# A change to a kernel

A Trainium2 kernel in raw Bass for eight cores. Each change is traced through the code before it is run; then its result is given, and at the end why.

## The inputs

From the reference program:

~~~python
kernel_name = 'mk_perceiver_d1_seqx_r4_063c63'
~~~

The reference program's inputs, by name, type and shape, before any split over the cores:

~~~text
x: float32 [4, 256, 256]
ctx_1024: float32 [4, 4096, 256]
mask_BxS2_bf0: bool [4, 4096]
L0_xattn_Wq: float32 [256, 256]
L0_xattn_bq: float32 [256]
L0_xattn_Wkv: float32 [256, 512]
L0_xattn_bkv: float32 [512]
L0_xattn_Wout: float32 [256, 256]
L0_xattn_bout: float32 [256]
L0_attn_Wq: float32 [256, 256]
L0_attn_Wk: float32 [256, 256]
L0_attn_Wv: float32 [256, 256]
L0_attn_Wo: float32 [256, 256]
L0_attn_W_gamma: float32 [16]
L0_attn_b_gamma: float32 [16]
L0_attn_W_lambda: float32 [16]
L0_attn_b_lambda: float32 [16]
L0_ffn_gate_w: float32 [8, 256]
L0_ffn_wg: float32 [8, 128, 256]
L0_ffn_wu: float32 [8, 128, 256]
L0_ffn_wd: float32 [8, 256, 128]
L0_ffn_sg: float32 [128, 256]
L0_ffn_su: float32 [128, 256]
L0_ffn_sd: float32 [256, 128]
~~~

## The kernel

This version passes the check below. Parts that the changes do not touch are left out, as marked.

~~~python
from contextlib import ExitStack
import numpy as np
import concourse.bass as bass
import concourse.mybir as mybir
F32 = mybir.dt.float32
F32R = mybir.dt.float32r
BF16 = mybir.dt.bfloat16
U8 = mybir.dt.uint8
ALU = mybir.AluOpType
ACT = mybir.ActivationFunctionType
AX = mybir.AxisListType
CORES = 8
P = 128
B, T, D = 4, 256, 256
S = 4096
H, HD = 16, 16
NC = D // P
NQ = T // P
OWN = 1
CH = 512
NCH = S // CH
KT = S // P
HP = P // HD
PAIRS = H // 2
HALF = S // 2
STEPS_PAIR = 16
STEPS = PAIRS * STEPS_PAIR
BLOCKS = 2 * NQ * NCH
ROW = 64
AUX = 3
USED = AUX + 3 * HD
K_PARTS = (0, 0, 1)
Q_PARTS = (0, 1, 0)
SLOTS = 6
PROBS = 4
RAW = 2
PARTS = 4
LAG = 2
LOWS = 4
SCALE = HD ** -0.5
LN_EPS = 1e-5
NORM_EPS2 = 1e-24
E, F = 8, 128
GROUPS = E // 2
HPB = 4
KS = D + H
SPLIT_PASSES = [(w, t, c) for c in range(NC) for w, t in ((0, 0), (0, 1), (1, 0))]
FIRST_PIECES = [(0, 0, 2), (0, 2, 4), (1, 0, 4), (0, 4, 6), (0, 6, 7), (0, 7, 8), (1, 4, 6), (1, 6, 8)]
CB = 2 * NQ
BEHIND_KEYS = {(6, 0): 1, (6, 1): 1}
WOVEN = 2
TRAIL = {(6, 0): 2, (6, 1): 2, (7, 0): 2}
PRE_UNITS = 2 * (NCH - 3) * WOVEN + sum(BEHIND_KEYS.values()) + sum(TRAIL.values())
LOOP = (
    "WsSSWSsPSWSsPPWSSsPPWSsPPWSsPSWSsPPWSSsPWSPsSWSPsX",
    "WPsSSWPPSsWSPPsSWSPPSWsSPPWSSTPWSsPPWSSsPPWSsPSWSPsX",
    "WPsSSWPPsSWPPsSWSPsSWSsPPWSSsPPWSTPSWSsPPWSSsPPWSsSPWX",
    "sPSWSsPPSWSsPPWSPsSWSPPSWsSPPSWSsPPSWSsPPWSSTPWSsPX",
    "WPsSSWPPsSWPPsSWSsPSWSsPPSWSsPPWSSsPPWSTSPWSsPSWSPsX",
    "WPPSSWsPPSWSsPPSWsSPPWSSsPPWSTSPWSsPSWPSsSWPPPWSsSPWX",
    "sPSWSsPPSWSsPPWSSsPWSsPSWSsPPWSsPPSWSsPPWSsSPWSPPSDX",
    "PTSSPPSDSPPSTSDSPPPSSPPSOSPPSSPPSUSSPPPPP",
)
def make_units():
    units, order = [], []
    first = [p * BLOCKS + b for p, c0, c1 in FIRST_PIECES for b in range(CB * c0, CB * c1)]
    for g in first[0:2 * PRE_UNITS:2]:
        units.append((g, 2))
    left = first[2 * PRE_UNITS:] + list(range(2 * BLOCKS, PAIRS * BLOCKS))
    assert left == list(range(left[0], PAIRS * BLOCKS))
    at, count = left[0], {k: 0 for k in "SPTXDOU"}
    for what in "".join(LOOP):
        if what in "Ws":
            n = 2 if what == "W" and at + 1 < PAIRS * BLOCKS else 1
            order.append(("unit", len(units)))
            units.append((at, n))
            at += n
            continue
        if what == "T":
            order.append(("unit", len(units)))
            units.append(("turn", count["T"]))
        else:
            order.append((what, count[what]))
        count[what] += 1
    assert at == PAIRS * BLOCKS and count == {"S": STEPS, "P": STEPS, "T": PAIRS - 1, "X": PAIRS - 1, "D": 3, "O": 1, "U": 1}
    return units, order
UNITS, ORDER = make_units()
LAST_UNIT = {p: max(n for n, u in enumerate(UNITS) if u[0] != "turn" and u[0] // BLOCKS <= p < (u[0] + u[1]) / BLOCKS) for p in range(PAIRS)}
LAST_BLOCKS = LAST_UNIT[PAIRS - 1]
TURN_UNIT = {u[1]: n for n, u in enumerate(UNITS) if u[0] == "turn"}
PIECE_START = {p * BLOCKS + CB * c0: f"piece{p}_{c0}" for p, c0, _ in FIRST_PIECES}
WARM = {"first": 26, "acc": 3, "x1": 2, "x1T": 2, "gates": 9, "scan": 1, "mix": 4, "ln3": 7, "copy": 3}
def build(nc, x, ctxT_in, mask, carry_in, Wq, Wk, Wv, Wout, wlast_in, cols_in, rows_all, AqT, AkT, AvT, AoT, gateT, guT, downT, out):
    with ExitStack() as top:
        sems = {}
        def sem(name):
            if name not in sems:
                sems[name] = top.enter_context(nc.semaphore(name))
            return sems[name]
        def sb(name, shape, dt=F32, scope=top):
            return scope.enter_context(nc.sbuf_tensor(name, shape, dt))
        ps = top.enter_context(nc.psum_tensor("ps", [P, 8, 512], F32))
        q_parts = nc.dram_tensor("q_parts", (2, D, T), F32)
        x_sb = sb("x_sb", [P, NQ, D])
        ident = sb("ident", [P, P])
        identb = sb("identb", [P, P], BF16)
        stats = sb("stats", [P, NQ, 6])
        mv = sb("mv", [P, NQ, 2])
        veps = sb("veps", [P, NQ])
        rstd = sb("rstd", [P, NQ])
        newt = sb("newt", [P, NQ])
        mhalf = sb("mhalf", [P, NQ])
        cols = sb("cols", [P, 2 * NC + 3])
        bk_col, bq_col = cols[:, 0:NC], cols[:, NC:2 * NC]
        half_rows, not_first = cols[:, 2 * NC:2 * NC + 2], cols[:, 2 * NC + 2:2 * NC + 3]
        zerob = sb("zerob", [P, P], BF16)
        scratch = ExitStack()
        q_high = sb("q_high", [P, NC, T], F32R, scope=scratch)
        scratch.close()
        o_un = sb("o_un", [P, 512])[:, 0:(H - 2) * NQ * (HD + 1)].rearrange("p (h q c) -> p h q c", h=H - 2, q=NQ)
        carry = sb("carry", [H, 1])
        bc = sb("bc", [P, 2 * D + 4 * H])
        bv_bc, bout_bc = bc[:, 0:D], bc[:, D:2 * D]
        gl_bc = bc[:, 2 * D:2 * D + 4 * H].rearrange("p (i h) -> p i h", i=4)
        scrap = sb("scrap", [P, 1])
        scratch = ExitStack()
        sxn = sb("sxn", [P, NQ, D], scope=scratch)
        scratch.close()
        wout_sb = sb("wout_sb", [P, NC, D])
        scratch = ExitStack()
        q_low = sb("q_low", [P, NC, T], F32R, scope=scratch)
        scratch.close()
        accS = sb("accS", [P, T])
        mean_of = sb("mean_of", [P, P])
        sb("behind_q_low", [P, P])
        region = ExitStack()
        ctx_high = [sb(f"ctx_high{i}", [P, NC, CH], F32R, scope=region) for i in range(PARTS)]
        ctx_low = [sb(f"ctx_low{i}", [P, NC, CH], F32R, scope=region) for i in range(PARTS)]
        region.close()
        late = ExitStack()
        third = [sb(f"kslot{4 + i}", [P, HALF], F32R, scope=late) for i in range(2)]
        aqT = sb("aqT", [P, NC, D], scope=late)
        akx = sb("akx", [P, NC, KS], scope=late)
        avT = sb("avT", [P, NC, D], scope=late)
        aoT = sb("aoT", [P, NC, D], scope=late)
        starts = sb("starts", [P, HPB, P], scope=late)
        block_mask = sb("block_mask", [P, HP, HD], scope=late)
        spread = sb("spread", [H, H, HD], scope=late)
        wlast = sb("wlast", [P, 2, D + 2], scope=late)
        late.close()
        sb("region", [P, 2 * PARTS * NC * CH])
        keys = ExitStack()
        kp0 = sb("kp0", [P, 2, S], F32R, scope=keys)
        keys.close()
        last = ExitStack()
        gu = sb("gu", [P, NC, GROUPS * 512 + 256], scope=last)
        wd = sb("wd", [P, E + 1, D], scope=last)
        ao_pad = sb("ao_pad", [P, HPB, D], scope=last)
        gT = sb("gT", [P, NC, E], scope=last)
        lower = sb("lower", [P, E, E], scope=last)
        zeros = sb("zeros", [H, P], scope=last)
        last.close()
        sb("keys", [P, 2 * S])
        loop = ExitStack()
        scratch = ExitStack()
        wk = [sb(f"wk_{n}", [P, NC, D], F32R, scope=scratch) for n in ("high", "low")]
        wv = [sb(f"wv_{n}", [P, NC, D], F32R, scope=scratch) for n in ("high", "low")]
        scratch.close()
        late_p = [sb(f"pT{i}", [P, 4, T], scope=loop) for i in range(2, PROBS)]
        mask_u8 = sb("mask_u8", [KT, P], U8, scope=loop)
        mrow = sb("mrow", [KT, P], scope=loop)
        kslot0 = sb("kslot0", [P, HALF], F32R, scope=loop)
        scratch = ExitStack()
        wk_sb = sb("wk_sb", [P, NC, D], scope=scratch)
        wv_sb = sb("wv_sb", [P, NC, D], scope=scratch)
        wq_sb = sb("wq_sb", [P, NC, D], scope=scratch)
        sxnT = sb("sxnT", [P, NC, T], scope=scratch)
        scratch.close()
        kslot1 = sb("kslot1", [P, HALF], F32R, scope=loop)
        kslot2 = sb("kslot2", [P, HALF], F32R, scope=loop)
        kslot3 = sb("kslot3", [P, HALF], F32R, scope=loop)
        kslot = [kslot0, kslot1, kslot2, kslot3, *third]
        qall = sb("qall", [P, PAIRS, T], F32R, scope=loop)
        pm = sb("pm", [P, PAIRS * BLOCKS], scope=loop)
        nm = sb("nm", [P, 2, 2 * NQ], scope=loop)
        mt = sb("mt", [P, 2, NQ, P], scope=loop)
        raw = ExitStack()
        ctx_raw = [sb(f"ctx_raw{i}", [P, NC, CH], scope=raw) for i in range(RAW)]
        raw.close()
        pT = [sb(f"pT{i}", [P, 4, T], scope=loop) for i in range(2)] + late_p
        keys = ExitStack()
        kp1 = sb("kp1", [P, 2, S], F32R, scope=keys)
        keys.close()
        ahead_of = ExitStack()
        on = sb("on", [P, NQ, D], scope=ahead_of)
        onT = sb("onT", [P, NC, T], scope=ahead_of)
        rden = sb("rden", [P, NQ, H - 2], scope=ahead_of)
        ahead_of.close()
        sb("keys1", [P, 2 * S], scope=loop)
        kp = [kp0, kp1]
        vall = sb("vall", [P, H, KT, HD + 1], scope=loop)
        loop.close()
        rec = ExitStack()
        rlast = sb("rlast", [P, NQ, 2], scope=rec)
        x1T = sb("x1T", [P, NC, T], scope=rec)
# ... lines 206 to 239 left out
        out_sb = sb("out_sb", [P, D], scope=rec)
        rec.close()
        block = top.enter_context(nc.Block())
        NCK = 2 * NCH
        FILL = 16 * 2 * len(K_PARTS)
        LATE = (8 + HPB) * 16
        Q_ROWS = 16 * 2 * len(Q_PARTS)
        def key_bank(c):
            return 4 if c == 1 else 2
        def unit_bank(n):
            if n < PRE_UNITS:
                return 6 if n % 2 else 4
            return 6 if UNITS[n][0] == "turn" or UNITS[n][1] == 1 and n != LAST_BLOCKS else 4
        def score_bank(s):
            return 2 - 2 * (s % 2)
        def read_ahead(n):
            return max(m for m in range(n) if unit_bank(m) == unit_bank(n)) + 1
        def half_slot(pair, half):
            return (2 * pair + half) % SLOTS
        def low_done(c):
            return (sem("ctx_low_first"), c + 1) if c < LOWS else (sem("ctx_low_rest"), c - LOWS + 1)
        def query_rows(a, r, part):
            row = ROW * a + AUX + HD * r
            return qall[row:row + HD, 2:PAIRS, :].bitcast(F32), q_parts[part].rearrange("(c a e) t -> a e c t", a=2, e=HD)[a][:, 2:PAIRS, :]
        def own_rows(pair, a, r):
            head, row = HD * (2 * pair + a), ROW * a + AUX + HD * r
            return qall[row:row + HD, pair, :].bitcast(F32), (q_high, q_low)[Q_PARTS[r]][head:head + HD, 0, :].bitcast(F32)
        @block.sync
        def _(sp):
            def second_rows():
                sp.wait_ge(sem("q_high"), 1)
                sp.wait_ge(sem("q_low"), 1)
                for a in range(2):
                    for r in range(len(Q_PARTS)):
                        sp.dma_start(*own_rows(1, a, r)).then_inc(sem("q_rows1"), 16)
            def load_chunk(c):
                if c >= RAW:
                    sp.wait_ge(*low_done(c - RAW))
                sp.dma_start(ctx_raw[c % RAW][:, :, :], ctxT_in[c]).then_inc(sem(f"ctx_loaded{c % RAW}"), 16)
            def key_rows(pair, dst, dst_lo, lo, hi, done):
                g, p0 = divmod(2 * pair, HP)
                for a in range(2):
                    for r, part in enumerate(K_PARTS):
                        row = ROW * a + AUX + HD * r
                        sp.dma_start(dst[row:row + HD, dst_lo:dst_lo + hi - lo].bitcast(F32),
                                     kp[g][p0 + a:P:HP, part, lo:hi].bitcast(F32)).then_inc(done, 16)
            def piece(pair, c0, c1):
                sp.wait_ge(sem("k_low"), NC * c1 - 1)
                key_rows(pair, kslot[half_slot(pair, c0 // 4)], c0 * CH % HALF, c0 * CH, c1 * CH, sem(f"piece{pair}_{c0}"))
            def fill(pair, half):
                i = half_slot(pair, half)
                key_rows(pair, kslot[i], 0, half * HALF, (half + 1) * HALF, sem(f"slot_filled{i}"))
            def mask_rows(half):
                sp.wait_ge(sem("slot_ones"), 2 * half + 2)
                for a in range(2):
                    sp.dma_start(kslot[half][ROW * a:ROW * a + 1, :].bitcast(F32).rearrange("o (c k) -> o c k", k=P),
                                 mrow[half * KT // 2:(half + 1) * KT // 2, :]).then_inc(sem(f"aux_rows{half}"), 16)
            def copy_aux(half, i):
                sp.wait_ge(sem(f"aux_rows{half}"), 32)
                for a in range(2):
                    sp.dma_start(kslot[i][ROW * a:ROW * a + AUX, :].bitcast(F32),
                                 kslot[half][ROW * a:ROW * a + AUX, :].bitcast(F32)).then_inc(sem(f"aux_rows{i}"), 16)
# ... lines 302 to 334 left out
            for half in range(2):
                sp.wait_ge(sem("v_proj"), 2 * (NCH - 2 + 2 * half))
                copy_aux(half, 4 + half)
                fill(2, half)
# ... lines 339 to 347 left out
                    sp.wait_ge(sem("s2_done"), STEPS_PAIR * (pair - 3) + STEPS_PAIR // 2 * (half + 1))
                    fill(pair, half)
                if pair == 4:
                    for i in range(2):
                        sp.wait_ge(sem(f"slot_filled{half_slot(2, i)}"), FILL)
                        sp.wait_ge(sem(f"slot_filled{half_slot(3, i)}"), FILL)
                    for q, c0, _ in FIRST_PIECES:
                        sp.wait_ge(sem(f"piece{q}_{c0}"), FILL)
                    sp.dma_start(gT[:, :, :], gateT.rearrange("(c p) n -> p c n", p=P)).then_inc(sem("late_loaded"), 16)
                    sp.dma_start(gu[:, :, :], guT.rearrange("(c p) n -> p c n", p=P)).then_inc(sem("late_loaded"), 16)
                    sp.dma_start(wd[:, :, :], downT.rearrange("e f d -> f e d")).then_inc(sem("late_loaded"), 16)
                    sp.wait_ge(sem("ao_padded"), 1)
                    for hh in range(HPB):
                        sp.dma_start(ao_pad[32 * hh:32 * hh + HD, :, :],
                                     AoT.rearrange("(b a r e) o -> b r e a o", a=4, r=2, e=HD)[hh // 2, hh % 2]).then_inc(sem("late_loaded"), 16)
            sp.wait_ge(sem("late_loaded"), LATE)
            sp.wait_ge(sem("out_ready"), 1)
            sp.dma_start(out, out_sb[:, :]).then_inc(sem("out_stored"), 16)
            sp.wait_ge(sem("out_stored"), 16)
        @block.gpsimd
        def _(pool):
            pool.memset(identb[:, :], 0.0).then_inc(sem("pool_const"), 1)
            pool.memset(ident[:, :], 0.0).then_inc(sem("pool_const"), 1)
            pool.memset(mhalf[:, :], -0.5).then_inc(sem("pool_const"), 1)
            pool.memset(mt[:, :, :, :], 0.0).then_inc(sem("pool_const"), 1)
            pool.memset(zerob[:, :], 0.0).then_inc(sem("pool_const"), 1)
            pool.wait_ge(sem("pool_const"), 5)
            for m in (identb, ident):
                pool.affine_select(out=m[:, :], in_=m[:, :], compare_op=ALU.not_equal, fill=1.0, base=0, pattern=[[-1, P]],
                                   channel_multiplier=1).then_inc(sem("ident_ready"), 1)
            pool.memset(mt[:, :, :, 0:P:ROW], 1.0).then_inc(sem("mt_ones"), 1)
            def slot_ones(half):
                for a in range(2):
                    pool.memset(kslot[half][ROW * a:ROW * a + AUX, :].bitcast(F32), 1.0).then_inc(sem("slot_ones"), 1)
                    pool.wait_ge(sem("slot_ones"), 2 * half + a + 1)
            pool.wait_ge(sem("mt_ones"), 1)
            slot_ones(0)
            pool.wait_ge(sem("q_zero"), 1)
            for a in range(2):
                pool.memset(qall[ROW * a:ROW * a + 1, :, :].bitcast(F32), 1.0).then_inc(sem("q_ones"), 1)
            pool.wait_ge(sem("q_ones"), 2)
            def inverse_root(name, n):
                pool.wait_ge(sem(name + "_var"), 1)
                pool.tensor_tensor(rstd[:, 0:n], veps[:, 0:n], mhalf[:, 0:n], ALU.pow).then_inc(sem(name + "_root"), 1)
            def split_low(c):
                pool.wait_ge(sem("ctx_highs"), c + 1)
                if c >= PARTS:
                    pool.wait_ge(sem("v_proj"), 2 * (c - PARTS + 1))
                pool.tensor_tensor(ctx_low[c % PARTS][:, :, :], ctx_raw[c % RAW][:, :, :], ctx_high[c % PARTS][:, :, :].bitcast(F32),
                                   ALU.subtract).then_inc(sem("ctx_low_rest"), 1)
            inverse_root("ln1", NQ)
            pool.wait_ge(sem("wv_high"), 1)
            pool.tensor_tensor(wv[1][:, :, :], wv_sb[:, :, :], wv[0][:, :, :].bitcast(F32), ALU.subtract).then_inc(sem("wv_low"), 1)
            pool.memset(vall[:, :, :, HD], 1.0).then_inc(sem("v_ones"), 1)
            split_low(4)
            pool.wait_ge(sem("q_proj"), NC)
            slot_ones(1)
            split_low(5)
            split_low(6)
            split_low(7)
            def split_max(pair):
                par = pair % 2
                part = sem("mt_parts")
                pool.wait_ge(sem("nm_ready"), pair + 1)
                if pair == 0:
                    pool.wait_ge(sem("mt_ones"), 1)
                if pair >= 2:
                    pool.wait_ge(sem("mt_turned"), pair - 1)
                highs, lows = mt[:, par, :, 1:P:ROW], mt[:, par, :, 2:P:ROW]
                own = nm[:, par, :].rearrange("p (q a) -> p q a", q=NQ)
                pool.tensor_copy(highs.bitcast(F32R), own).then_inc(part, 1)
                pool.wait_ge(part, 2 * pair + 1)
                pool.tensor_tensor(lows, own, highs, ALU.subtract).then_inc(part, 1)
            def constants():
                made = sem("made")
                for m, v in ((spread, 0.0), (starts, 0.0), (block_mask, 1.0)):
                    pool.memset(m[:, :, :], v).then_inc(made, 1)
                pool.memset(mean_of[:, :], 1.0 / D).then_inc(made, 1)
                pool.wait_ge(made, 4)
                pool.affine_select(out=spread[:, :, :], in_=spread[:, :, :], compare_op=ALU.not_equal, fill=1.0, base=0,
                                   pattern=[[-1, H], [0, HD]], channel_multiplier=1).then_inc(made, 1)
                pool.affine_select(out=starts[:, :, :], in_=starts[:, :, :], compare_op=ALU.not_equal, fill=1.0, base=0,
                                   pattern=[[0, HPB], [-1, P]], channel_multiplier=1).then_inc(made, 1)
                pool.affine_select(out=block_mask[:, :, :], in_=block_mask[:, :, :], compare_op=ALU.is_ge, fill=0.0, base=0,
                                   pattern=[[-HD, HP], [0, HD]], channel_multiplier=1).then_inc(made, 1)
                pool.wait_ge(made, 7)
                pool.affine_select(out=block_mask[:, :, :], in_=block_mask[:, :, :], compare_op=ALU.is_ge, fill=0.0, base=HD - 1,
                                   pattern=[[HD, HP], [0, HD]], channel_multiplier=-1).then_inc(sem("consts"), 1)
                pool.wait_ge(sem("bc_loaded"), 32)
                pool.wait_ge(sem("ln1_normed"), NQ)
                pool.tensor_tensor(x_sb[:, :, :], x_sb[:, :, :], bout_bc.unsqueeze(1).broadcast_to([P, NQ, D]),
                                   ALU.add).then_inc(sem("xb_ready"), 1)
                for i, by in ((0, -1.0 / HD), (1, -1.0), (2, 1.0 / HD)):
                    pool.tensor_scalar(gl_bc[:, i, :], gl_bc[:, i, :], by, 1.0, ALU.mult, ALU.mult).then_inc(sem("gates_scaled"), 1)
            def last_constants():
                for i in range(2):
                    pool.wait_ge(sem(f"slot_filled{half_slot(2, i)}"), FILL)
                    pool.wait_ge(sem(f"slot_filled{half_slot(3, i)}"), FILL)
                for q, c0, _ in FIRST_PIECES:
                    pool.wait_ge(sem(f"piece{q}_{c0}"), FILL)
                pool.memset(zeros[:, :], 0.0).then_inc(sem("last_made"), 1)
                pool.memset(lower[:, :, :], 1.0).then_inc(sem("last_made"), 1)
                pool.wait_ge(sem("last_made"), 2)
                pool.affine_select(out=lower[:, :, :], in_=lower[:, :, :], compare_op=ALU.is_gt, fill=0.0, base=0,
                                   pattern=[[1, E], [-1, E]], channel_multiplier=0).then_inc(sem("consts"), 1)
                pool.wait_ge(sem("consts"), 2)
                pool.memset(ao_pad[:, :, :], 0.0).then_inc(sem("ao_padded"), 1)
            for pair in range(PAIRS):
                split_max(pair)
                if pair == 1:
                    pool.wait_ge(sem("v_evacuated"), NCK)
                    constants()
                if pair == 3:
                    last_constants()
            inverse_root("ln2", NQ)
            tok_heads = lambda t, q: t[:, q, :].rearrange("p (h e) -> p h e", h=H)
            def scale_keys(q):
                return pool.tensor_tensor(tok_heads(kk, q), tok_heads(k_sb, q),
                                          sm["kscale"][:, q * H:(q + 1) * H].unsqueeze(2).broadcast_to([P, H, HD]), ALU.mult)
            def weight(hg):
                pool.wait_ge(sem("affinity_copied"), hg + 1)
                pool.wait_ge(sem("scan_done"), hg + 1)
                pool.tensor_tensor(dec[hg][:, :, :], dec[hg][:, :, :], aff[hg][:, :, :], ALU.mult).then_inc(sem("weighted_first"), 1)
# ... lines 471 to 480 left out
        def _(pe):
            def transpose(dst, src, idt, **k):
                return pe.matmul(dst, src, idt, start=True, stop=True, is_transpose=True, **k)
            def turn_tiles(name, bank, src):
                for c in range(NC):
                    for t in range(NQ):
                        m = transpose(ps[:, bank, (c * NQ + t) * P:(c * NQ + t + 1) * P], src[:, t, c * P:(c + 1) * P], ident[:, :])
                m.then_inc(sem(name), 1)
            def keep_zero(n, bank):
                for _ in range(n):
                    m = pe.matmul(ps[:, bank, :], zerob[:, :], identb[:, :].unsqueeze(1).broadcast_to([P, 4, P]), start=True, stop=True)
                return m
            def keep_warm(n, bank):
                for _ in range(n):
                    pe.matmul(ps[:, bank, :], identb[:, :], identb[:, :].unsqueeze(1).broadcast_to([P, 4, P]), start=True, stop=True)
            def project_keys(c, g):
                if g == 0:
                    pe.wait_ge(*low_done(c))
                if c >= 2:
                    pe.wait_ge(sem("k_low"), (1 if c == 2 else 2 * c - 1) + g)
                for n, (wi, ti, dc) in enumerate(SPLIT_PASSES):
                    part = (ctx_high, ctx_low)[ti][c % PARTS]
                    m = pe.matmul(ps[:, key_bank(c) + g, :], wk[wi][:, dc, g * P:(g + 1) * P], part[:, dc, :],
                                  start=n == 0, stop=n == len(SPLIT_PASSES) - 1)
                m.then_inc(sem("k_proj"), 1)
            def project_values(c, half):
                if c == 0:
                    pe.wait_ge(sem("wv_low"), 1)
                else:
                    pe.wait_ge(sem("v_evacuated"), 2 * c - 1 + half)
                for j in range(2):
                    t = 2 * half + j
                    for n, (wi, ti, dc) in enumerate(SPLIT_PASSES):
                        part = (ctx_high, ctx_low)[ti][c % PARTS]
                        m = pe.matmul(ps[:, half, j * D:(j + 1) * D], part[:, dc, t * P:(t + 1) * P], wv[wi][:, dc, :],
                                      start=n == 0, stop=n == len(SPLIT_PASSES) - 1)
                m.then_inc(sem("v_proj"), 1)
            def project_queries(g):
                for c in range(NC):
                    m = pe.matmul(ps[:, 6 + g, 0:T], wq_sb[:, c, g * P:(g + 1) * P], sxnT[:, c, :], start=c == 0, stop=c == NC - 1)
                m.then_inc(sem("q_proj"), 1)
            def max_block(g, bank):
                pair, b = divmod(g, BLOCKS)
                kc, qt, a = b // 4, b // 2 % 2, b % 2
                rows = slice(ROW * a, ROW * a + USED)
                return pe.matmul(ps[:, bank, :], qall[rows, pair, qt * P:(qt + 1) * P],
                                 kslot[half_slot(pair, kc // 4)][rows, kc % 4 * CH:(kc % 4 + 1) * CH], start=True, stop=True)
            def unit(n):
                g0, blocks = UNITS[n]
# ... lines 530 to 537 left out
                for g in range(g0, g0 + blocks):
                    pair, b = divmod(g, BLOCKS)
                    if b == 0 and pair < 2:
                        pe.wait_ge(sem(f"q_rows{pair}"), Q_ROWS)
                    if g == 2 * BLOCKS:
                        pe.wait_ge(sem("q_rows_rest"), Q_ROWS)
                    if g in PIECE_START:
                        pe.wait_ge(sem(PIECE_START[g]), FILL)
                        pe.wait_ge(sem(f"aux_rows{half_slot(pair, b // 16)}"), 32)
                    elif pair >= 2 and b % 16 == 0:
                        i = half_slot(pair, b // 16)
                        pe.wait_ge(sem(f"slot_filled{i}"), FILL * ((pair - 2) // 3 + 1))
# ... lines 550 to 552 left out
            def turn_acc(pair, bank):
                pe.wait_ge(sem("acc_copied"), pair + 1)
                for qt in range(NQ):
                    m = transpose(ps[:, bank, qt * P:(qt + 1) * P], accS[:, qt * P:(qt + 1) * P], ident[:, :])
                m.then_inc(sem("unit_filled"), 1)
            def turn_max(pair):
                pe.wait_ge(sem("mt_parts"), 2 * pair + 2)
                if pair:
                    pe.wait_ge(sem("exp_done"), STEPS_PAIR * pair - 1)
                else:
                    pe.wait_ge(sem("k_low"), NCK)
                for qt in range(NQ):
                    m = transpose(ps[:, score_bank(STEPS_PAIR * pair), qt * P:(qt + 1) * P], mt[:, pair % 2, qt, :], ident[:, :])
                m.then_inc(sem("mt_turned"), 1)
            def scores(s):
# ... lines 568 to 574 left out
                for j in range(2):
                    kt = 2 * u + j
                    for a in range(2):
                        rows = slice(ROW * a, ROW * a + USED)
                        m = pe.matmul(ps[:, score_bank(s) + a, j * T:(j + 1) * T],
                                      kslot[half_slot(pair, kt // 16)][rows, kt % 16 * P:(kt % 16 + 1) * P], qall[rows, pair, :],
                                      start=True, stop=True)
                m.then_inc(sem("s2_done"), 1)
            def weigh(s):
                pair, u = divmod(s, STEPS_PAIR)
                pe.wait_ge(sem("exp_done"), s + 1)
                if s == 0:
                    pe.wait_ge(sem("acc_zero"), 1)
                    pe.wait_ge(sem("v_ones"), 1)
                if u == 0 and pair:
                    pe.wait_ge(sem("acc_copied"), pair)
                for i in range(4):
                    m = pe.matmul(ps[32 * i:32 * i + HD + 1, 7, 0:T], vall[:, 2 * pair + i // 2, 2 * u + i % 2, :],
                                  pT[s % PROBS][:, i, :], start=u == 0, stop=u == STEPS_PAIR - 1, tile_position=(0, 32 * i))
                m.then_inc(sem("pv_done"), 1)
            def centre(i):
                pe.wait_ge(sem("late_loaded"), LATE)
                pe.wait_ge(sem("consts"), 1)
                pe.wait_ge(sem("unit_read"), LAST_BLOCKS + 1)
                if i:
                    pe.wait_ge(sem("centred"), i)
                w = (aqT, akx, avT)[i]
                for c in range(NC):
                    m = pe.matmul(ps[:, 4, 0:D], mean_of[:, :], w[:, c, 0:D], start=c == 0, stop=c == NC - 1)
                m.then_inc(sem("drained"), 1)
            def turn_others():
                pe.wait_ge(sem("on_ready"), 1)
                turn_tiles("drained", 4, on)
            def weigh_others():
                pe.wait_ge(sem("onT_ready"), 1)
                pe.wait_ge(sem("wout_loaded"), 16)
                for t in range(NQ):
                    for c in range(NC):
                        m = pe.matmul(ps[:, 4, t * D:(t + 1) * D], onT[:, c, t * P:(t + 1) * P], wout_sb[:, c, :],
                                      start=c == 0, stop=c == NC - 1)
                m.then_inc(sem("drained"), 1)
# ... lines 616 to 632 left out
            n = 0
            for c in range(3, NCH):
                for i in range(2):
                    project_keys(c, i)
# ... lines 637 to 640 left out
                    for _ in range(WOVEN):
                        unit(n)
                        n += 1
            for c in range(NCH - LAG, NCH):
                for i in range(2):
                    project_values(c, i)
# ... lines 647 to 651 left out
            for what, i in ORDER:
                if what == "S":
                    scores(i)
                elif what == "P":
                    weigh(i)
                elif what == "unit":
                    unit(i)
                elif what == "X":
                    turn_max(i + 1)
                elif what == "D":
                    centre(i)
                elif what == "O":
                    turn_others()
                else:
# ... lines 666 to 695 left out
            def head_of(hg, hh):
                return HP * (hh // 2) + 2 * hg + hh % 2
            def decay_rows(hg):
                if hg >= 2:
                    pe.wait_ge(sem("scan_done"), hg - 1)
                for hh in range(HPB):
                    h = head_of(hg, hh)
                    m = transpose(ps[:, 6 + hg % 2, hh * P:(hh + 1) * P], rho_own[:, h:h + 1].broadcast_to([P, P]), ident[:, :])
                m.then_inc(sem("decay_rows"), 1)
# ... lines 705 to 714 left out
            for hh in range(HPB):
                for g in range(4):
                    rows = slice(32 * g, 32 * (g + 1))
                    m = pe.matmul(ps[:, g, hh * P:(hh + 1) * P], vT[rows, hh // 2, :], q_half[hh % 2][rows, hh // 2, :],
                                  start=True, stop=True, tile_position=(32 * g, 0))
# ... lines 720 to 731 left out
            def mix(hg):
                if hg < 3:
                    pe.wait_ge(sem("weighted_first"), hg + 1)
                else:
                    pe.wait_ge(sem("weighted_rest"), 1)
                if hg:
                    pe.wait_ge(sem("yT_ready"), hg)
                for hh in range(HPB):
                    h = head_of(hg, hh)
                    m = pe.matmul(ps[32 * hh:32 * hh + HD, 5, hg * P:(hg + 1) * P], kk[:, OWN, h * HD:(h + 1) * HD], dec[hg][:, hh, :],
                                  start=True, stop=True, tile_position=(0, 32 * hh))
                m.then_inc(sem("mixed"), 1)
            def y_part(hg):
                pe.wait_ge(sem("yT_ready"), hg + 1)
                if hg == 0:
                    pe.wait_ge(sem("scan_done"), 4)
                return pe.matmul(ps[:, 7, 0:D], yT[:, hg, :], ao_pad[:, hg, :], start=hg == 0, stop=hg == 3)
# ... lines 749 to 772 left out
            y_part(3).then_inc(sem("y_proj"), 1)
            keep_warm(WARM["ln3"], 6)
            pe.wait_ge(sem("ln3_centred"), 1)
            for c in range(NC):
                m = transpose(ps[:, 3, c * P:(c + 1) * P], xn3[:, c * P:(c + 1) * P], ident[:, :])
            m.then_inc(sem("x_turned"), 1)
            keep_warm(WARM["copy"], 6)
            pe.wait_ge(sem("xT_ready"), NQ + 1)
            for c in range(NC):
                m = pe.matmul(ps[:, 7, 0:E], xn3T[:, c, :], gT[:, c, :], start=c == 0, stop=c == NC - 1)
            m.then_inc(sem("logits"), 1)
            def gate_up(i):
                width = 256 if i == GROUPS else 512
                for c in range(NC):
                    m = pe.matmul(ps[:, i, 0:width], xn3T[:, c, :], gu[:, c, i * 512:i * 512 + width],
                                  start=c == 0, stop=c == NC - 1)
                m.then_inc(sem("gu_done"), 1)
            def turn_hidden(i):
                bank = (5, 6, 0, 1, 2)[i]
                experts = (E,) if i == GROUPS else (2 * i, 2 * i + 1)
                pe.wait_ge(sem("h_ready"), experts[-1] + 1)
                for n, e in enumerate(experts):
                    m = transpose(ps[:, bank, n * P:(n + 1) * P], h_sb[:, e, :], ident[:, :])
                m.then_inc(sem("h_turned"), 1)
            def down(i):
                pe.wait_ge(sem("hT_ready"), i + 1)
                if i == 0:
                    pe.wait_ge(sem("logits_read"), 1)
                for e in ((E,) if i == GROUPS else (2 * i, 2 * i + 1)):
                    m = pe.matmul(ps[:, 7, 0:D], hT[:, e, :], wd[:, e, :], start=e == 0, stop=e == E)
                return m
            gate_up(0)
            gate_up(1)
            gate_up(2)
            gate_up(3)
            turn_hidden(0)
            gate_up(GROUPS)
            turn_hidden(1)
            down(0)
            turn_hidden(2)
            down(1)
            turn_hidden(3)
            down(2)
            turn_hidden(GROUPS)
            down(3)
            down(GROUPS).then_inc(sem("down_done"), 1)
        @block.scalar
        def _(act):
            def copy(dst, src):
                return act.activation(dst, src, ACT.Copy)
            act.dma_start(cols[:, :], cols_in).then_inc(sem("cols_loaded"), 16)
            act.dma_start(wq_sb[:, :, :], Wq).then_inc(sem("wq_loaded"), 16)
            def split_high(c):
                act.wait_ge(sem(f"ctx_loaded{c % RAW}"), 16 * (c // RAW + 1))
                if c >= PARTS:
                    act.wait_ge(sem("v_proj"), 2 * (c - PARTS + 1))
                copy(ctx_high[c % PARTS][:, :, :], ctx_raw[c % RAW][:, :, :]).then_inc(sem("ctx_highs"), 1)
            def key_high(c, g):
                act.wait_ge(sem("k_proj"), 2 * c + g + 1)
                act.activation(kp[g][:, 0, c * CH:(c + 1) * CH], ps[:, key_bank(c) + g, :], ACT.Identity,
                               bias=bk_col[:, g:g + 1]).then_inc(sem("k_high"), 1)
            def values(c, half):
                act.wait_ge(sem("v_proj"), 2 * c + half + 1)
                kt = 4 * c + 2 * half
                copy(vall[:, :, kt:kt + 2, 0:HD].rearrange("p h k e -> p k h e"),
                     ps[:, half, :].rearrange("p (k h e) -> p k h e", k=2, h=H)).then_inc(sem("v_evacuated"), 1)
            def query_high(g):
                act.wait_ge(sem("q_proj"), g + 1)
                act.activation(q_high[:, g, :], ps[:, 6 + g, 0:T], ACT.Identity, bias=bq_col[:, g:g + 1]).then_inc(sem("q_high"), 1)
            act.wait_ge(sem("wk_loaded"), 16)
            copy(wk[0][:, :, :], wk_sb[:, :, :]).then_inc(sem("wk_high"), 1)
            split_high(0)
            split_high(1)
            act.wait_ge(sem("wv_loaded"), 16)
            copy(wv[0][:, :, :], wv_sb[:, :, :]).then_inc(sem("wv_high"), 1)
            act.wait_ge(sem("cols_loaded"), 16)
            key_high(0, 0)
            key_high(0, 1)
            split_high(2)
            key_high(1, 0)
            key_high(1, 1)
            act.wait_ge(sem("ln1_turned"), 1)
            copy(sxnT[:, :, :], ps[:, 7, :].rearrange("p (c t) -> p c t", c=NC)).then_inc(sem("ln1T_ready"), 1)
            split_high(3)
            values(0, 0)
            for g in range(NC):
                query_high(g)
            def first_rows(part):
                act.wait_ge(sem("q_low" if part else "q_high"), 1)
                for a in range(2):
                    for r in range(len(Q_PARTS)):
                        if Q_PARTS[r] == part:
                            act.dma_start(*own_rows(0, a, r)).then_inc(sem("q_rows0"), 16)
            first_rows(0)
            key_high(2, 0)
            first_rows(1)
            values(0, 1)
            key_high(2, 1)
            for c in range(3, NCH):
                for i in range(2):
                    key_high(c, i)
                    values(c - LAG, i)
                    if (c, i) == (3, 0):
                        split_high(4)
                if c + LAG < NCH:
                    split_high(c + LAG)
            def qrow(pair):
                act.wait_ge(sem("mt_turned"), pair + 1)
                for a in range(2):
                    copy(qall[ROW * a:ROW * a + AUX, pair, :],
                         ps[ROW * a:ROW * a + AUX, score_bank(STEPS_PAIR * pair), 0:T]).then_inc(sem("qrow_ready"), 1)
            for c in range(NCH - LAG, NCH):
                for i in range(2):
                    if (c, i) == (NCH - 1, 1):
                        qrow(0)
                    values(c, i)
            for s in range(STEPS + 2):
                pair, u = divmod(s, STEPS_PAIR)
                if s < STEPS:
# ... lines 892 to 915 left out
            def queries(i):
                act.activation(q_half[i][:, :, :], ps[:, 5, 0:T].rearrange("p (g t) -> p g t", g=NC), ACT.Copy,
                               scale=half_rows[:, i:i + 1]).then_inc(sem("qv_copied"), 1)
# ... lines 919 to 932 left out
            def mixed(hg):
                act.wait_ge(sem("mixed"), hg + 1)
                copy(yT[:, hg, :], ps[:, 5, hg * P:(hg + 1) * P]).then_inc(sem("yT_ready"), 1)
# ... lines 936 to 945 left out
            def gated(i):
                act.wait_ge(sem("gu_done"), i + 1)
                width = 1 if i == GROUPS else 2
                act.activation(silu[:, 2 * i:2 * i + width, :], ps[:, i, 0:width * F].rearrange("p (e f) -> p e f", e=width),
                               ACT.Silu, scale=rstd[:, 0:1]).then_inc(sem("silu_done"), 1)
            def hidden(i):
                act.wait_ge(sem("h_turned"), i + 1)
                n = 1 if i == GROUPS else 2
                copy(hT[:, 2 * i:2 * i + n, :], ps[:, (5, 6, 0, 1, 2)[i], 0:n * P].rearrange("p (e t) -> p e t", e=n)).then_inc(sem("hT_ready"), 1)
# ... lines 955 to 961 left out
        def _(dve):
            def refine(name, y, v, tmp):
                step = sem(name + "_newton")
                dve.wait_ge(sem(name + "_root"), 1)
                dve.scalar_tensor_tensor(out=tmp, in0=y, scalar=-0.5, in1=y, op0=ALU.mult, op1=ALU.mult).then_inc(step, 1)
                dve.wait_ge(step, 1)
                dve.tensor_tensor(tmp, tmp, v, ALU.mult).then_inc(step, 1)
                dve.wait_ge(step, 2)
                dve.scalar_tensor_tensor(out=y, in0=tmp, scalar=1.5, in1=y, op0=ALU.add, op1=ALU.mult).then_inc(step, 1)
                dve.wait_ge(step, 3)
            def moments(had, tiles):
                n = len(tiles)
                for i, src in enumerate(tiles):
                    dve.bn_stats(stats[:, i, :], src).then_inc(sem("ln_stats"), 1)
                dve.wait_ge(sem("ln_stats"), had + n)
                for i in range(n):
                    dve.bn_aggr(mv[:, i, :], stats[:, i, :]).then_inc(sem("ln_aggr"), 1)
                dve.wait_ge(sem("ln_aggr"), had + n)
            def variance(name, n):
                dve.tensor_scalar(veps[:, 0:n], mv[:, 0:n, 1], LN_EPS, None, ALU.add).then_inc(sem(name + "_var"), 1)
            def normalise(name, tiles):
                n = len(tiles)
                refine(name, rstd[:, 0:n], veps[:, 0:n], newt[:, 0:n])
                for i, (src, dst) in enumerate(tiles):
                    dve.tensor_scalar(dst, src, mv[:, i, 0:1], rstd[:, i:i + 1], ALU.subtract, ALU.mult).then_inc(sem(name + "_normed"), 1)
            def split_low(c):
                dve.wait_ge(sem("ctx_highs"), c + 1)
                dve.tensor_tensor(ctx_low[c][:, :, :], ctx_raw[c % RAW][:, :, :], ctx_high[c][:, :, :].bitcast(F32),
                                  ALU.subtract).then_inc(sem("ctx_low_first"), 1)
            def key_low(c, g):
                cols = slice(c * CH, (c + 1) * CH)
                dve.wait_ge(sem("k_high"), 2 * c + g + 1)
                dve.scalar_tensor_tensor(out=kp[g][:, 1, cols], in0=ps[:, key_bank(c) + g, :], scalar=bk_col[:, g:g + 1],
                                         in1=kp[g][:, 0, cols].bitcast(F32), op0=ALU.add, op1=ALU.subtract).then_inc(sem("k_low"), 1)
            def query_low(g):
                dve.wait_ge(sem("q_high"), g + 1)
                dve.scalar_tensor_tensor(out=q_low[:, g, :], in0=ps[:, 6 + g, 0:T], scalar=bq_col[:, g:g + 1],
                                         in1=q_high[:, g, :].bitcast(F32), op0=ALU.add, op1=ALU.subtract).then_inc(sem("q_low"), 1)
            def read_unit(n):
                g0, blocks = UNITS[n]
                bank = unit_bank(n)
                dve.wait_ge(sem("unit_filled"), n + 1)
                if g0 == "turn":
                    for a in range(2):
                        m = dve.tensor_reduce(o_un[:, 2 * blocks + a, :, :],
                                              ps[:, bank, 0:T].rearrange("p (q a j c) -> p a q c j", q=NQ, a=2, j=2)[:, a, :, 0:HD + 1, :],
                                              AX.X, ALU.add)
                    m.then_inc(sem("unit_read"), 1)
                    return
                dve.tensor_reduce(pm[:, g0:g0 + blocks], ps[:, bank:bank + blocks, :], AX.X, ALU.max).then_inc(sem("unit_read"), 1)
                for pair in range(PAIRS):
                    if n == LAST_UNIT[pair]:
                        dve.wait_ge(sem("unit_read"), n + 1)
                        if pair >= 2:
                            dve.wait_ge(sem("mt_parts"), 2 * (pair - 1))
                        dve.tensor_reduce(nm[:, pair % 2, :], pm[:, pair * BLOCKS:(pair + 1) * BLOCKS].rearrange("p (c r) -> p r c", r=2 * NQ),
                                          AX.X, ALU.max, negate=True).then_inc(sem("nm_ready"), 1)
            dve.memset(qall[:, :, :].bitcast(F32), 0.0).then_inc(sem("q_zero"), 1)
            dve.wait_ge(sem("wk_high"), 1)
            dve.tensor_tensor(wk[1][:, :, :], wk_sb[:, :, :], wk[0][:, :, :].bitcast(F32), ALU.subtract).then_inc(sem("wk_low"), 1)
            split_low(0)
            dve.wait_ge(sem("x_loaded"), 16)
            ln1_tiles = [(x_sb[:, t, :], sxn[:, t, :]) for t in range(NQ)]
            moments(0, [src for src, _ in ln1_tiles])
            variance("ln1", NQ)
            split_low(1)
            normalise("ln1", ln1_tiles)
            dve.wait_ge(sem("cols_loaded"), 16)
            key_low(0, 0)
            key_low(0, 1)
            dve.wait_ge(sem("mask_loaded"), 16)
            dve.tensor_scalar(mrow[:, :], mask_u8[:, :], -3e38, None, ALU.mult).then_inc(sem("mask_ready"), 1)
            split_low(2)
            key_low(1, 0)
            key_low(1, 1)
            query_low(0)
            split_low(3)
            query_low(1)
            key_low(2, 0)
            key_low(2, 1)
            n = 0
            for c in range(3, NCH):
                for i in range(2):
                    key_low(c, i)
                    for _ in range(BEHIND_KEYS.get((c, i), 0) + WOVEN):
                        read_unit(n)
                        n += 1
            for n in range(n, PRE_UNITS):
                read_unit(n)
            dve.wait_ge(sem("unit_read"), PRE_UNITS)
            dve.memset(ps[:, 7, :], 0.0).then_inc(sem("acc_zero"), 1)
            for n in range(PRE_UNITS, LAST_BLOCKS + 1):
                read_unit(n)
            def centre(i):
                w = (aqT, akx, avT)[i]
                dve.wait_ge(sem("drained"), i + 1)
                dve.tensor_tensor(w[:, :, 0:D], w[:, :, 0:D], ps[:, 4, 0:D].unsqueeze(1).broadcast_to([P, NC, D]),
                                  ALU.subtract).then_inc(sem("centred"), 1)
            for what, i in ORDER[ORDER.index(("unit", LAST_BLOCKS)) + 1:]:
                if what == "unit":
                    read_unit(i)
                elif what == "D":
                    centre(i)
            dve.wait_ge(sem("centred"), 2)
            dve.tensor_reduce(akx[:, :, D:KS], akx[:, :, 0:D].rearrange("p c (h e) -> p c h e", h=H), AX.X, ALU.add).then_inc(sem("keys_summed"), 1)
            o_q = o_un[:, :, :, :].rearrange("p h q c -> p q h c")
            rest = (H - 2) * HD
            for i in range(SLOTS):
                dve.wait_ge(sem(f"slot_filled{i}"), FILL * 2)
            dve.wait_ge(sem("unit_read"), len(UNITS))
            dve.reciprocal(rden[:, :, :], o_q[:, :, :, HD]).then_inc(sem("on_parts"), 1)
            dve.tensor_copy(on[:, :, rest:D], bv_bc[:, rest:D].unsqueeze(1).broadcast_to([P, NQ, 2 * HD])).then_inc(sem("on_parts"), 1)
            dve.wait_ge(sem("on_parts"), 2)
            dve.tensor_tensor(on[:, :, 0:rest].rearrange("p q (h e) -> p q h e", h=H - 2), o_q[:, :, :, 0:HD],
                              rden[:, :, :].unsqueeze(3).broadcast_to([P, NQ, H - 2, HD]), ALU.mult).then_inc(sem("on_parts"), 1)
            dve.wait_ge(sem("on_parts"), 3)
            dve.tensor_tensor(on[:, :, 0:rest], on[:, :, 0:rest], bv_bc[:, 0:rest].unsqueeze(1).broadcast_to([P, NQ, rest]),
                              ALU.add).then_inc(sem("on_ready"), 1)
            dve.wait_ge(sem("drained"), 4)
            dve.tensor_copy(onT[:, :, :], ps[:, 4, :].rearrange("p (c t) -> p c t", c=NC)).then_inc(sem("onT_ready"), 1)
            dve.wait_ge(sem("drained"), 5)
            dve.wait_ge(sem("xb_ready"), 1)
            dve.tensor_tensor(x_sb[:, :, :], ps[:, 4, :].rearrange("p (q e) -> p q e", q=NQ), x_sb[:, :, :], ALU.add).then_inc(sem("xb_ready"), 1)
            dve.wait_ge(sem("xb_ready"), 2)
            for t in range(NQ):
                dve.wait_ge(sem("last_proj"), 2 * t + 1)
                dve.reciprocal(rlast[:, t, :], ps[:, 2 * t, D:D + 2]).then_inc(sem("x1_part"), 1)
                dve.wait_ge(sem("x1_part"), 2 * t + 1)
                for a in range(2):
                    dve.wait_ge(sem("last_proj"), 2 * t + a + 1)
                    dve.scalar_tensor_tensor(out=x_sb[:, t, :], in0=ps[:, 2 * t + a, 0:D], scalar=rlast[:, t, a:a + 1], in1=x_sb[:, t, :],
                                             op0=ALU.mult, op1=ALU.add).then_inc(sem("x1_ready" if a else "x1_part"), 1)
                    if a == 0:
                        dve.wait_ge(sem("x1_part"), 2 * t + 2)
            dve.wait_ge(sem("x1_ready"), NQ)
            moments(NQ, [x_sb[:, t, :] for t in range(NQ)])
            variance("ln2", NQ)
            dve.wait_ge(sem("ln2_var"), 1)
            dve.tensor_scalar(floor2[:, :], veps[:, :], NORM_EPS2, None, ALU.mult).then_inc(sem("k_sums"), 1)
            step_n = {}
            def chain(name, ins):
                step_n[name] = step_n.get(name, 0) + 1
                ins.then_inc(sem(name), 1)
                dve.wait_ge(sem(name), step_n[name])
# ... lines 1106 to 1137 left out
            def scan(hg):
                dve.wait_ge(sem("decay_rows"), hg + 1)
                dve.tensor_tensor_scan(flat(dec[hg][:, :, :]), ps[:, 6 + hg % 2, :], flat(starts[:, :, :]), 0.0,
                                       ALU.mult, ALU.add).then_inc(sem("scan_done"), 1)
            def weight(hg):
                dve.wait_ge(sem("affinity"), 1)
                dve.wait_ge(sem("scan_done"), hg + 1)
                dve.tensor_tensor(flat(dec[hg][:, :, :]), flat(dec[hg][:, :, :]), ps[:, hg, :], ALU.mult).then_inc(sem("weighted_rest"), 1)
# ... lines 1146 to 1167 left out
            moments(2 * NQ, [x_sb[:, OWN, :]])
            dve.tensor_scalar(xn3[:, :], x_sb[:, OWN, :], mv[:, 0, 0:1], None, ALU.subtract).then_inc(sem("ln3_centred"), 1)
            variance("ln3", 1)
            refine("ln3", rstd[:, 0:1], veps[:, 0:1], newt[:, 0:1])
# ... lines 1172 to 1174 left out
            chain("route", dve.tensor_reduce(mx1[:, :], lg[:, :], AX.X, ALU.max))
            dve.tensor_scalar(lg[:, :], lg[:, :], mx1[:, :], None, ALU.subtract).then_inc(sem("lg_shifted"), 1)
            dve.wait_ge(sem("lg_exp"), 1)
            chain("route", dve.tensor_reduce(sum1[:, :], pr[:, :], AX.X, ALU.add))
# ... lines 1179 to 1199 left out
def kernel(x, ctx_1024, mask_BxS2_bf0, L0_xattn_Wq, L0_xattn_bq, L0_xattn_Wkv, L0_xattn_bkv, L0_xattn_Wout, L0_xattn_bout,
# ... lines 1201 to 1209 left out
    tiles = lambda w: w.reshape(NC, P, -1).transpose(1, 0, 2)
    cols = np.zeros((P, 2 * NC + 3), np.float32)
    cols[np.arange(P) // HD % 2 == 0, 2 * NC] = 1.0
    cols[np.arange(P) // HD % 2 == 1, 2 * NC + 1] = 1.0
    cols[1:, 2 * NC + 2] = 1.0
    cols[:, 0:NC] = bkv[spread_heads].reshape(NC, P).T
    cols[:, NC:2 * NC] = np.asarray(L0_xattn_bq).reshape(NC, P).T
    wlast = np.zeros((P, 2, D + 2), np.float32)
    for i in range(4):
# ... lines 1219 to 1221 left out
    shared = {
        "Wq": a(tiles(np.asarray(L0_xattn_Wq))), "Wk": a(tiles(Wkv[:, spread_heads])), "Wv": a(tiles(Wkv[:, D:])),
        "Wout": a(tiles(np.asarray(L0_xattn_Wout))), "wlast": wlast, "cols": cols,
        "rows": a(np.concatenate([bkv[D:], *(np.asarray(w) for w in (L0_xattn_bout, L0_attn_W_gamma, L0_attn_b_gamma,
                                                                     L0_attn_W_lambda, L0_attn_b_lambda))])),
# ... lines 1227 to 1233 left out
    for core in range(CORES):
        b, half = divmod(core, 2)
        front, own = xs[b, 0:P][::-1], xs[b, half * P:(half + 1) * P]
        maps.append({"x": a(tiles(np.concatenate([front, own]))),
                     "ctxT": a(cs[b].T.reshape(NC, P, NCH, CH).transpose(2, 1, 0, 3)), "mask": a(ms[b]),
                     "carry": np.full((H, 1), half, np.float32), **shared})
    nc = bacc.Bacc("TRN2", target_bir_lowering=False)
    args = [nc.dram_tensor(f"in_{n}", v.shape, mybir.dt.from_np(v.dtype), kind="ExternalInput").ap()
            for n, v in ((n, maps[0][n]) for n in ("x", "ctxT", "mask", "carry", *shared))]
    o = nc.dram_tensor("own_out", (P, D), F32, kind="ExternalOutput").ap()
# ... lines 1244 to 1248 left out
~~~

## The check

Each version is built for the chip and then run in the instruction-level simulator with its race detector on. The run must end, and the outputs must be finite and agree with the reference within bounds. A version can fail by a data race, a semaphore race, a deadlock, NaN or inf, wrong values, a read of memory that it has not written, or a refusal by the build. The simulator fills memory that was never written with NaN and refuses most reads of bytes that still belong to an earlier tile.

## Change 1, to the kernel above

~~~diff
--- before.py
+++ after.py
@@ -36,6 +36,7 @@
 RAW = 2
 PARTS = 4
 LAG = 2
+COPIED = 5
 LOWS = 4
 SCALE = HD ** -0.5
 LN_EPS = 1e-5
@@ -117,6 +118,9 @@
         scratch = ExitStack()
         q_high = sb("q_high", [P, NC, T], F32R, scope=scratch)
         scratch.close()
+        scratch = ExitStack()
+        k_copy = [sb("k_copy0", [P, CH], scope=scratch)]
+        scratch.close()
         o_un = sb("o_un", [P, 512])[:, 0:(H - 2) * NQ * (HD + 1)].rearrange("p (h q c) -> p h q c", h=H - 2, q=NQ)
         carry = sb("carry", [H, 1])
         bc = sb("bc", [P, 2 * D + 4 * H])
@@ -125,6 +129,9 @@
         scrap = sb("scrap", [P, 1])
         scratch = ExitStack()
         sxn = sb("sxn", [P, NQ, D], scope=scratch)
+        scratch.close()
+        scratch = ExitStack()
+        k_copy.append(sb("k_copy1", [P, CH], scope=scratch))
         scratch.close()
         wout_sb = sb("wout_sb", [P, NC, D])
         scratch = ExitStack()
@@ -404,7 +411,17 @@
             slot_ones(1)
             split_low(5)
             split_low(6)
-            split_low(7)
+            def key_low(c, g):
+                cols = slice(c * CH, (c + 1) * CH)
+                pool.wait_ge(sem("k_copied"), 2 * (c - COPIED) + g + 1)
+                pool.wait_ge(sem("k_high"), 2 * c + g + 1)
+                pool.wait_ge(sem("k_low"), 2 * c + g)
+                pool.tensor_tensor(kp[g][:, 1, cols], k_copy[g][:, :], kp[g][:, 0, cols].bitcast(F32), ALU.subtract).then_inc(sem("k_low"), 1)
+            for c in range(COPIED, NCH):
+                for g in range(NC):
+                    key_low(c, g)
+                if c == COPIED:
+                    split_low(7)
             def split_max(pair):
                 par = pair % 2
                 part = sem("mt_parts")
@@ -829,6 +846,10 @@
                 copy(ctx_high[c % PARTS][:, :, :], ctx_raw[c % RAW][:, :, :]).then_inc(sem("ctx_highs"), 1)
             def key_high(c, g):
                 act.wait_ge(sem("k_proj"), 2 * c + g + 1)
+                if c >= COPIED:
+                    if c > COPIED:
+                        act.wait_ge(sem("k_low"), 2 * c + g - 1)
+                    act.activation(k_copy[g][:, :], ps[:, key_bank(c) + g, :], ACT.Identity, bias=bk_col[:, g:g + 1]).then_inc(sem("k_copied"), 1)
                 act.activation(kp[g][:, 0, c * CH:(c + 1) * CH], ps[:, key_bank(c) + g, :], ACT.Identity,
                                bias=bk_col[:, g:g + 1]).then_inc(sem("k_high"), 1)
             def values(c, half):
@@ -1042,7 +1063,8 @@
             n = 0
             for c in range(3, NCH):
                 for i in range(2):
-                    key_low(c, i)
+                    if c < COPIED:
+                        key_low(c, i)
                     for _ in range(BEHIND_KEYS.get((c, i), 0) + WOVEN):
                         read_unit(n)
                         n += 1
~~~

### Trace

1. Hunks, in order.
 - `COPIED = 5`: a constant.
 - `k_copy0`, [128, 512] F32, 2048 B per partition, in a scratch scope between `q_high` and `o_un`.
 - `k_copy1`, same size, between `sxn` and `wout_sb`.
 - Pool: `split_low(7)` moves behind the chunk 5 keys. A new Pool `key_low` for c = 5, 6, 7 reads `k_copy[g]` and `kp[g]` part 0, writes `kp[g]` part 1, waits on `k_copied`, `k_high`, `k_low` and increments `k_low`.
 - ACT `key_high`: for c >= 5 a second activation from bank `key_bank(c) + g` into `k_copy[g]`, with a `k_low` wait for c > 5.
 - DVE: `key_low` is issued only for c < 5.

2. Space. `q_high` is 2*256*4 = 2048 B, and `k_copy0` and `o_un` are each 512*4 = 2048 B. `sxn`, `k_copy1` and `wout_sb` are also 2048 B each. Every scratch scope is closed before the next allocation, so nothing grows. The new names are aliases: `k_copy0` on `q_high` and `o_un`, `k_copy1` on `sxn` and `wout_sb`.

3. Legality. Pool reads `k_copy` and `kp`, both in SBUF, and writes SBUF, so the Trainium skill's rule that GpSimd cannot touch PSUM is met. The F32R output of a subtract has the form of `split_low`. ACT reads PSUM with a bias column and writes F32 SBUF. Numerically, ps + bias in F32 minus the rounded high part is what the DVE form computed. This closes.

4. `k_low` has two incrementing engines. DVE gives c = 0..4, values 1 to 10. Pool's first increment waits for `2 * 5 + 0` = 10, so 11 follows all ten. (5,1) waits 11 and gives 12, (6,0) waits 12 and gives 13, and (7,1) waits 15 and gives 16. Can a wait be met by a different increment? PE at (5,0) waits 9 and at (5,1) waits 10, both DVE values. PE at (6,0) waits 11, a Pool value. The sequence is total, so this closes.

5. Key banks. Chunks from 2 on use banks 2 and 3. PE (6,0) overwrites bank 2 after `k_low` 11. Pool's 11 waited for `k_high` 11, and ACT issues the `k_copied` activation before it on its strict FIFO; Pool also waits for `k_copied` 1 explicitly. Both PSUM reads precede the overwrite. For (7,1), PE waits 14, the increment after (6,1). `turn_max(0)` waits 16 before writing bank 2. DVE no longer reads these banks from c = 5 on. This closes.

6. Reuse of `k_copy`. ACT (6,0) waits 12+0-1 = 11, which is Pool's read of `k_copy0` for chunk 5. (6,1) waits 12, (7,0) waits 13, (7,1) waits 14. Each slot is free before its rewrite. Pool waits 1, 2, ..., 6 on `k_copied`. This closes.

7. Does moving `split_low(7)` form a cycle? Pool (5,0) needs ACT (5,0), which needs `k_proj` 11, which needs `ctx_low_rest` 2 from `split_low(5)`, already issued. `split_low(6)` needs `ctx_highs` 7. ACT issues `split_high(6)` at the end of c = 4, after `v_proj` 6, which the chunk 2 values give. Pool (5,1) needs `k_proj` 12, and PE waits only on DVE's 10. `split_low(7)` needs `ctx_highs` 8, issued by ACT after values(3,1) and before key_high(6,0). PE (7,0) needs `ctx_low_rest` 4, and its `k_low` wait of 13 comes from chunk 6, which `split_low(7)` does not need. No cycle appears in the printed lines. Sync's exact order is left out (302 to 334), but its piece waits of 11 or less come before `split_low(7)`.

8. Consumers of part 1. `piece` waits `NC * c1 - 1`: for c1 = 6 this is 11, and pairs 0 and 1 use g = 0, whose chunk 5 low part is done at 11. For c1 = 7 it is 13 and for c1 = 8 it is 15, both g = 0 values. This closes.

9. `k_copy1` against `sxn`. The last `sxn` read is PE's turn, counted by `ln1_turned`. ACT waits for it before the `sxnT` copy, well before key_high(5,1). Against `wout_sb`: its load lies in left-out lines, so whether it comes after the last `k_copy1` read cannot be read here. The diff adds no wait to it. Open.

10. `k_copy0` against `o_un`. The first `o_un` write is the first turn unit, later than `PRE_UNITS`, and PE's steps there follow `k_low` 16. This closes.

11. `k_copy0` against readers of `q_high`. ACT first writes `k_copy0` in key_high(5,0), after `k_proj` 11. The readers are:
 - DVE `query_low(0)` and `query_low(1)`, issued before the DVE `key_low(4,0)` that gives `k_low` 9, which PE (5,0) awaits. Ordered.
 - the `q_rows0` DMAs, awaited by PE in unit 0 before project_keys(5,0). Ordered.
 - the `q_rows1` DMAs in `second_rows`: `own_rows(1, a, r)` reads `q_high` partitions 32 to 63, g = 0, for the r with `Q_PARTS` 0. Who awaits `q_rows1`?

12. The printed wait is in `unit`: `if b == 0 and pair < 2: pe.wait_ge(sem(f"q_rows{pair}"), Q_ROWS)`. For pair 1 this fires at block 32. By `FIRST_PIECES`, piece (0,0,2) is blocks 0 to 7, units 0 to 3; (0,2,4) is blocks 8 to 15, units 4 to 7; (1,0,4) starts at block 32, unit 8. DVE reads two units per (c, i) from c = 3, and PE fills `WOVEN` = 2 per (c, i) behind `project_keys`; the extra ones belong to c = 6. So units 0 to 3 fall at c = 3, 4 to 7 at c = 4, and unit 8 follows project_keys(5,0). PE gives `k_proj` 11 before it waits for `q_rows1`.

13. Can another chain order it? ACT's `k_low` wait applies only to c > 5. PE (5,0) waits `k_low` 9 and `ctx_low_rest` 2. Units 4 to 7 wait for `piece0_2`, a different DMA on the sync queue. The Trainium skill says completion is not FIFO per issuing engine and only the full count shows that a DMA landed, so an earlier issue alone proves nothing. An unseen sync wait on `q_rows1` before a chunk load could order it. The same holds for the stores of `q_high` into `q_parts`: their lines are left out, and the printed wait on what follows them, `q_rows_rest`, is at block 64, after all of chunk 7. In the version before, the next writer of these bytes was `o_un`, behind both waits.

14. Weighing. Semaphore counts, banks, slot reuse and cycles close. The fault found is ACT's write of `k_copy0` at chunk 5 over `q_high` bytes that DMAs may still read, with the printed waits on them too late. The `wout_sb` alias is a second open place of the same kind. The forecast is a data race reported at `k_copy0`, with the left-out sync lines as the remaining doubt.

Verdict before the run: it fails with a data race (chance of passing: 36 in 100).

### Result

The version failed with a data race.

~~~text
RaceCondition: Single-core race (core 0)
WRITE(k_copy0) without proper synchronization with prior op READ(q_high) that updates q_written0 to 16, but this WRITE only waited on q_written0 >= 0. The prior op is SDMA packets on HWDGE queue of SP (qSPDynamicHW) engines 0,1,2,3,4,5,6,7,8,9,10,11,12,13,14,15 (#33 on engine 0).
Prior Instruction I-98 :  SP DMACopy wait:S[q_high]>=2 out=[dt.float32@q_parts_set:[[256, 128], [32768, 2], [1, 256]]] in=[dt.float32@q_high_set:[[512, 128], [256, 2], [1, 256]]] queue=qSPDynamicHW mode=Copy oob_is_err=True cce_op=AluOpType.bypass single_packet=False ant_dge_precooked=True  update:S[q_written0]+=16
Current Instruction I-2929 : ACT Activation wait:S[k_proj]>=11 out=[dt.float32@k_copy0_set:[[512, 128], [1, 512]]] in=[dt.float32@ps_set+1024:[[4096, 128], [1, 512]], dt.float32@cols_set:[[7, 128], [1, 1]], 1, 0] func=ActivationFunctionType.Identity  update:S[k_copied]++1
~~~

## Trying a fix

Step 13 names it: the `q_parts` store bringing `q_written0` to 16 reads `q_high`, and the `k_copy0` write at `k_proj` 11 waits for neither it nor `q_rows1`. Private space closes this and step 9's open `wout_sb` overlap, where waits could stall ACT behind unseen sync lines.

~~~diff
--- before.py
+++ after.py
@@ -119,7 +119,4 @@
         q_high = sb("q_high", [P, NC, T], F32R, scope=scratch)
         scratch.close()
-        scratch = ExitStack()
-        k_copy = [sb("k_copy0", [P, CH], scope=scratch)]
-        scratch.close()
         o_un = sb("o_un", [P, 512])[:, 0:(H - 2) * NQ * (HD + 1)].rearrange("p (h q c) -> p h q c", h=H - 2, q=NQ)
         carry = sb("carry", [H, 1])
@@ -130,7 +127,4 @@
         scratch = ExitStack()
         sxn = sb("sxn", [P, NQ, D], scope=scratch)
-        scratch.close()
-        scratch = ExitStack()
-        k_copy.append(sb("k_copy1", [P, CH], scope=scratch))
         scratch.close()
         wout_sb = sb("wout_sb", [P, NC, D])
@@ -207,4 +201,5 @@
         kp = [kp0, kp1]
         vall = sb("vall", [P, H, KT, HD + 1], scope=loop)
+        k_copy = [sb(f"k_copy{g}", [P, CH], scope=loop) for g in range(NC)]
         loop.close()
         rec = ExitStack()
~~~

Both copies sit behind `vall`, over no earlier tensor, so the `q_high` and `wout_sb` overlaps vanish and no wait is added. The risk is space: the printed allocations reach about 206,100 B per partition, and 4,096 B more gives about 210,200 B, under the about 208 KiB the Trainium skill leaves. Tensors of `rec` could reach these bytes only after the last Pool read. A fault hidden in left-out lines remains possible. Chance of passing: 86 in 100.

The patched version passed the check.

The pass confirms that private space behind `vall` removes the reported pair and still fits the build. It was not run on a chip. The patch cures the fault without added waits and keeps the low parts on Pool; it gives up the reuse of space, 4096 B per partition. No run moved `k_copy0` alone and left `k_copy1` on its old bytes, so a fault at `wout_sb` is not shown. That added waits could stall ACT is a guess at left-out lines.

## Why change 1 failed

The deciding rule is the detector's, and the Trainium skill's DMA page agrees: a DMA's full completion count, not its issue or a part of the count, tells that it has finished. An engine's write to bytes that a DMA on the sync queue reads must be ordered behind that count, or behind the full count of a later DMA of the same queue on the same engines, by its own wait or through other waits, and the wait for `k_proj` 11 brings no such order from the store.

Before the change, `o_un` was the next writer of these bytes, at the first turn unit. The printed wait on `q_rows_rest` is at block 64, past the 28 pre-units (56 blocks). The lines that would order the `q_rows_rest` loads behind `q_written0` are left out.

A chip could store key values into `q_parts` as queries if the DMA were late; how likely the timing makes that is not run.

The trace in hindsight. The forecast was right. Steps 11 to 13 decided it: ACT's chunk 5 write over `q_high` with DMA reads outstanding. The message names the `q_parts` store, which step 11's list of readers omits and step 13 adds. The `q_rows1` pair of steps 12 and 13 is not shown by the message; the patched version takes both copies off the old bytes. Step 12 is wrong that the extra units all belong to c = 6, since `TRAIL` also has two at (7, 0); units 0 to 8 do not move by it. Step 13 names only a sync wait before a chunk load as what could order the `q_rows1` reads: one before the `piece0_2` loads would do it too, through unit 4. Step 7 on sync's order, step 9 on `wout_sb`, and the doubt in step 13 rested on left-out lines. The result settles that no unseen wait ordered the store. The patched run does not show whether the `wout_sb` load was ordered behind `k_copy1`, since the patched version no longer shares those bytes.

To carry over. When a new scratch buffer is laid over an older one, list every access to the old bytes that may still be running, DMA stores to DRAM included, and find what orders the new first write behind each one. For an engine's write after the read of a DMA on the sync queue, that is a wait on the DMA's full completion count, or on that of a later DMA of the same queue on the same engines, made directly or reached through other waits. Otherwise give the buffer bytes of its own where the space total allows.
